# A change to a kernel

A Trainium2 kernel in raw Bass. Each change is traced through the code before it is run; then its result is given, and at the end why.

## The inputs

The reference program's inputs, by name, type and shape:

~~~text
x: float32 [64, 64, 256]
ctx_2048: float32 [64, 64, 256]
L0_xattn_Wg: float32 [32, 64]
L0_xattn_bg: float32 [32]
L0_xattn_Wtheta: float32 [32, 64]
L0_xattn_btheta: float32 [32]
L0_xattn_Wphi: float32 [32, 64]
L0_xattn_bphi: float32 [32]
L0_xattn_Wz: float32 [64, 32]
L0_xattn_bz: float32 [64]
L0_xattn_gamma: float32 [64]
L0_xattn_beta: float32 [64]
L1_xattn_ln1_w: float32 [256]
L1_xattn_ln1_b: float32 [256]
L1_xattn_ln2_w: float32 [256]
L1_xattn_ln2_b: float32 [256]
L1_xattn_maa_x: float32 [256]
L1_xattn_maa_w1: float32 [256, 160]
L1_xattn_maa_w2: float32 [5, 32, 256]
L1_xattn_maa_stack: float32 [5, 256]
L1_xattn_time_decay: float32 [256]
L1_xattn_decay_w1: float32 [256, 64]
L1_xattn_decay_w2: float32 [64, 256]
L1_xattn_faaaa: float32 [32, 8]
L1_xattn_Wr: float32 [256, 256]
L1_xattn_Wk: float32 [256, 256]
L1_xattn_Wv: float32 [256, 256]
L1_xattn_Wg: float32 [256, 256]
L1_xattn_Wo: float32 [256, 256]
L1_xattn_gn_w: float32 [256]
L1_xattn_gn_b: float32 [256]
L1_xattn_ffn_maa_k: float32 [256]
L1_xattn_ffn_maa_r: float32 [256]
L1_xattn_ffn_Wk: float32 [256, 256]
L1_xattn_ffn_Wr: float32 [256, 256]
L1_xattn_ffn_Wv: float32 [256, 256]
~~~

## The kernel

This version passes the check below. Parts that the changes do not touch are left out, as marked.

~~~python
from contextlib import ExitStack
import concourse.bass as bass
from concourse import mybir
F32 = mybir.dt.float32
ALU = mybir.AluOpType
ACT = mybir.ActivationFunctionType
AX = mybir.AxisListType
P = 128
WARM_0, WARM_1, WARM_A, WARM_B, WARM_C, WARM_D = 8, 2, 2, 2, 6, 17
B, C, T, CI = 64, 64, 256, 32
L, E, H, S = C, T, 32, 8
EPS = 1e-5
PAIRS = B // 2
QUADS = B // 4
NB = 8
CHUNKS = B // NB
TOK = NB * L
TILES = TOK // P
EC = E // P
L1 = L + 1
# ... lines 21 to 24 left out
WR, WK, WV, WG, WO, FK, FR, FV = range(8)
C_PROD, C_SELF, C_ONES, C_AVG, C_HALF, C_ID = 0, 8, 9, 10, 11, 12
ONES, AVG, HALF, ID = 0, 1, 2, 3
def wait(eng, sem, value):
    if isinstance(value, int) and value <= 0:
        return
    eng.wait_ge(sem, value)
def wait_apart(nc, dve, sem, value, spare):
    dve.wait_ge(sem, value)
    if not isinstance(value, int):
        nc.vector.memset(spare, 0.0)
def keep_warm(nc, lhs, rhs, bank, count):
    for _ in range(count):
        nc.tensor.matmul(bank[:, 0:T], lhs, rhs, start=True, stop=True)
def attention(nc, sem, t, d):
# ... lines 40 to 54 left out
    def inside(pi):
        return not isinstance(pi, int) or 0 <= pi < PAIRS
    ctx = ExitStack()
    with ctx:
# ... lines 59 to 82 left out
        def _(sp):
# ... lines 84 to 87 left out
            for dst, src in ((wg, d["Wg"]), (wzT, d["WzT"]), (bg, d["bg"]), (bz, d["bz"]), (bth, d["bth"]),
                             (bph[2 * CI:4 * CI, :], d["bph"])):
                sp.dma_start(dst[:, :], src).then_inc(s_w, 16)
# ... lines 91 to 103 left out
        def _(pool):
# ... lines 105 to 107 left out
            for dst, src in ((t["cst"][:, ONES:ID, :], d["cst"][:, C_ONES:C_ID, :]), (t["vec"], d["vec"]), (t["bnv"], d["bnv"]), (t["wsq"][:, 0:WO], d["wsq"][:, 0:WO]), (t["wsq"][:, FK:], d["wsq"][:, FK:]), (t["w1"], d["w1"]),
                             (t["w2"], d["w2"][0:P, :]), (t["dw1"], d["dw1"]), (t["s0"], d["s0"]),
                             (t["prev1"], d["prev1"]), (t["prev0"], d["prev0"])):
                pool.dma_start(dst[(slice(None),) * len(dst.shape)], src).then_inc(t["s_late"], 16)
            pool.dma_start(t["low_w"][0:MIX, :], d["w2"][P:P + MIX, :]).then_inc(t["s_late"], 16)
            pool.dma_start(t["low_w"][DEC:2 * DEC, :], d["dw2"]).then_inc(t["s_late"], 16)
            for e in range(S):
                rows = slice(HH * e, HH * e + HH)
                pool.dma_start(t["wsq"][rows, WO, :, :], d["wsq"][e:P:S, WO, :, :]).then_inc(t["s_late"], 16)
                pool.dma_start(t["gn_eh"][rows, :, :], d["vec"][e:P:S, GNW:GNB + 1, :]).then_inc(t["s_late"], 16)
            pool.wait_ge(t["s_late"], 16 * LATE)
            pool.wait_ge(s_cst, 16)
            first = t["cst"][:, ONES, 0:P:S]
            wv = t["wsq"][:, WV, :, :].rearrange("p c (g e) -> p (c g) e", e=S)
            wg = t["wsq"][:, WG, :, :].rearrange("p c (o h e) -> p (c o) h e", o=EC, e=S)
            s0 = t["s0"]
            idn = ident.rearrange("p (e h) -> p e h", e=S)
            nc.gpsimd.memset(t["pick"][:, :, :], 0.0).then_inc(s_pick, 1)
            nc.gpsimd.tensor_copy(t["turn_eh"][:, :, :], ident.rearrange("p (h e) -> p e h", e=S)).then_inc(s_pick, 1)
# ... lines 127 to 129 left out
            nc.gpsimd.tensor_copy(wg_eh[:, :, :].rearrange("p a (e h) -> p a h e", e=S), wg).then_inc(s_pick, 1)
# ... lines 131 to 134 left out
            for w_, at in ((2, 9), (1, 12)):
# ... lines 136 to 138 left out
                pool.wait_ge(s_pick, at + 3)
            nc.gpsimd.tensor_scalar(sum_v[:, :, 0], sum_v[:, :, 0], 1.0 / S, 1.0, ALU.mult, ALU.mult).then_inc(s_pick, 1)
            nc.gpsimd.tensor_scalar(sum_s[:, :, 0, :], sum_s[:, :, 0, :], 1.0 / S, 1.0, ALU.mult, ALU.mult).then_inc(s_pick, 1)
            nc.gpsimd.tensor_scalar(t["avg_eh"][:, :, :], sum_i[:, 0:1, :].broadcast_to([P, S, HH]), 1.0 / S, 1.0, ALU.mult, ALU.mult).then_inc(s_pick, 1)
            pool.wait_ge(s_pick, 18)
            nc.gpsimd.tensor_tensor(wv, wv, sum_v[:, :, 0:1].broadcast_to([P, EC * H, S]), ALU.subtract).then_inc(s_pick, 1)
            nc.gpsimd.tensor_tensor(s0[:, :, :, :], s0[:, :, :, :], sum_s[:, :, 0:1, :].broadcast_to([P, 2, S, B]), ALU.subtract).then_inc(s_pick, 1)
# ... lines 146 to 271 left out
        def _(dve):
# ... lines 273 to 276 left out
            def scale(pi, p, e):
# ... lines 278 to 281 left out
                for i in range(2):
                    nc.vector.tensor_scalar(pr[b][:, i, :], pr[b][:, i, :], ri[b][:, i:i + 1], None, ALU.mult).then_inc(s_scl, 1)
# ... lines 284 to 312 left out
            nc.vector.tensor_scalar(bgb[:, :], ones[:, :], bg[:, 0:1], None, ALU.mult).then_inc(s_bgb, 1)
# ... lines 314 to 322 left out
def norm_params(nc, sem, t):
# ... lines 324 to 326 left out
    with ctx:
# ... lines 328 to 352 left out
        def _(dve):
# ... lines 354 to 359 left out
            nc.vector.tensor_tensor(mv[:, 5:6], mv[:, 3:4], mv[:, 3:4], ALU.mult).then_inc(s_dev, 1)
# ... lines 361 to 366 left out
            nc.vector.tensor_tensor(t["bna"][:, :], mv[:, 6:7], t["bnv"][:, 0:1], ALU.mult).then_inc(s_par, 1)
            dve.wait_ge(s_par, 1)
            nc.vector.tensor_tensor(mv[:, 7:8], mv[:, 2:3], t["bna"][:, :], ALU.mult).then_inc(s_par, 1)
# ... lines 370 to 372 left out
def rwkv(nc, sem, t, d, out):
    wyz, cst, vec, wsq, low_w, xr_in = t["wyz"], t["cst"], t["vec"], t["wsq"], t["low_w"], t["x_chunk"]
    ident, ones_head, pick, gn_eh = cst[:, ID, :], cst[:, ONES, :], t["pick"], t["gn_eh"]
    turn_eh, avg_head = (t[x][:, :, :].rearrange("p e h -> p (e h)") for x in ("turn_eh", "avg_eh"))
    def col(v, c):
        return vec[:, v, c:c + 1]
    x_in, x_biased, z_ready = t["x_in"], sem("x_biased"), sem("z_ready")
    st1, mv1_s, ln1_var, ln1_rstd, zn_ready = sem("ln1_stats"), sem("ln1_moments"), sem("ln1_var"), sem("ln1_rstd"), sem("zn_ready")
    xn_ready, xprev, sx_ready, xm_ready = sem("xn_ready"), sem("xprev_ready"), sem("sx_ready"), sem("xm_ready")
    mix_tanh, mod_ready, x5_ready = sem("mix_tanh"), sem("modulated"), sem("x5_ready")
    dec_tanh, dec_done, dec_exp, w_ready = sem("decay_tanh"), sem("decay_done"), sem("decay_exp"), sem("w_ready")
    v_ready, k_ready, r_ready, gate_ready = sem("v_ready"), sem("k_ready"), sem("r_ready"), sem("gate_ready")
    a_done = sem("a_matmuls_done")
    v_spread = [sem("v_spread_0"), sem("v_spread_1")]
    ruk_ready, head_sum, bonus_ready = sem("ruk_ready"), sem("head_sum_done"), sem("bonus_ready")
    kv_ready, col_ready, scanned, prod_ready, prod_used, att_done = sem("kv_ready"), sem("col_ready"), sem("scanned"), sem("prod_ready"), sem("prod_used"), sem("att_done")
    att_copied, att_sq, var_ln, gn_rstd, gn_scaled, ag_ready = sem("att_copied"), sem("att_squared"), sem("var_ln"), sem("gn_rstd"), sem("att_scaled"), sem("att_gated")
    x1_ready, st2, mv2_s, ln2_var, ln2_rstd, zn2_ready = sem("x1_ready"), sem("ln2_stats"), sem("ln2_moments"), sem("ln2_var"), sem("ln2_rstd"), sem("zn2_ready")
    xn2_ready, xprev2, sx2_ready, xk_ready, xr_ready = sem("xn2_ready"), sem("xprev2_ready"), sem("sx2_ready"), sem("xk_ready"), sem("xr_ready")
# ... lines 392 to 399 stand in the diff
              "dec1": (dec_tanh, 1, 1), "h0": (bonus_ready, 1, 2), "h1": (bonus_ready, 2, 2),
              "v0": (v_ready, 1, 2), "v1": (v_ready, 2, 2), "k0": (k_ready, 1, 2), "k1": (k_ready, 2, 2),
              "r0": (r_ready, 1, 2), "r1": (r_ready, 2, 2), "g0": (gate_ready, 1, 2), "g1": (gate_ready, 2, 2)}
    for j in range(5):
        A_READ[f"w{j}a"], A_READ[f"w{j}b"] = (mod_ready, 2 * j + 1, 10), (mod_ready, 2 * j + 2, 10)
    NA, NA_COUNT = len(A_ORDER), len(A_COUNT)
    C_ORDER = ["var0", "var1", "o0", "o1", "T0", "T1", "k0", "k1", "r0", "r1", "v0", "v1"]
    C_READ = {"var0": (var_ln, 1, 2), "var1": (var_ln, 2, 2), "o0": (x1_ready, 1, 2), "o1": (x1_ready, 2, 2),
              "T0": (xn2_ready, 1, 2), "T1": (xn2_ready, 2, 2), "k0": (relu_ready, 1, 2), "k1": (relu_ready, 2, 2),
              "r0": (rr_ready, 1, 2), "r1": (rr_ready, 2, 2), "v0": (y_mid, 1, 2), "v1": (y_mid, 2, 2)}
    NC = len(C_ORDER)
    MIX_OF = [1, 2, 0, 3, 4]
    X5_READ_BY = ["dec1", "v1", "k1", "r1", "g1"]
    ctx = ExitStack()
    with ctx:
# ... lines 415 to 425 left out
        sx = sb("sx", [P, EC * NB, L])
        sx2 = sb("sx2", [P, EC * NB, L])
# ... lines 428 to 430 left out
        x5 = [sb(f"x5_{i}", [P, EC * NB, L]) for i in range(2)]
# ... lines 432 to 435 left out
        vb = [sb(f"vb_{h}", [P, S, TOK]) for h in range(2)]
        st = [sb(f"state_{q}", [P, 4, NB, L]) for q in range(2)]
        attc = sb("attc", [P, 2, TOK])
        bon = [sb(f"bonus_{h}", [P, TOK]) for h in range(2)]
# ... lines 440 to 443 left out
        kk = sb("kk", [P, EC, TOK])
        abank = [pb(f"ps_a{i}") for i in range(3)]
        cbank = [pb(f"ps_c{i}") for i in range(2)]
        w = [pb(f"ps_w{h}") for h in range(2)]
        att = pb("ps_att")
        block = ctx.enter_context(nc.Block())
        def bt(ap):
            return ap.rearrange("p (b t) -> p b t", t=L)
        def ab(name):
            return abank[A_ORDER.index(name) % 3]
        def wide(ap):
            return bt(ap).rearrange("p b (a t) -> p a b t", a=1).broadcast_to([P, 4, NB, L])
        def cb(name):
            return cbank[C_ORDER.index(name) % 2]
# ... lines 458 to 463 stand in the diff
        @block.sync
        def _(sp):
            def load_x(n):
                wait(sp, z_ready, n)
                sp.dma_start(xr_in[:, :, :], d["x"][bass.ds(n * TILES, TILES)].rearrange("a p f -> p a f")).then_inc(x_in, 16)
            def spread_v(n, h):
                sp.wait_ge(v_ready, n * 2 + h + 1)
                wait(sp, prod_used, n * 4 + 2 * h - 2)
                for i in range(S):
                    sp.dma_start(vb[h][i:P:S, :, :], v[h][:, :]).then_inc(v_spread[h], 16)
            def store(n):
                sp.wait_ge(out_ready, n * 2 + 2)
                sp.dma_start(out[bass.ds(n * TILES, TILES)].rearrange("a p f -> p a f"), y).then_inc(stored, 16)
            def body(n, c=True, a=True, x=True):
# ... lines 478 to 496 left out
        def _(pool):
            def rstd(n, var_sem, sem_out, src, dst):
                pool.wait_ge(var_sem, n * 2 + 2)
                nc.gpsimd.tensor_tensor(dst[:, 0, :], src[:, 0, :], t["mhalf"][:, :], ALU.pow).then_inc(sem_out, 1)
                pool.wait_ge(sem_out, n * 2 + 1)
                nc.gpsimd.tensor_tensor(dst[:, 1, :], src[:, 1, :], dst[:, 0, :], ALU.mult).then_inc(sem_out, 1)
            def prev(n, shift_sem, sem_out, src, dst):
                wait(pool, shift_sem, n)
                for c in range(EC):
                    nc.gpsimd.tensor_copy(dst[:, NB * c:NB * c + NB, 0], src[:, c, bass.ds(n * NB, NB)]).then_inc(sem_out, 1)
            def b_kv(n, p, h, q):
                if q == 0:
                    pool.wait_ge(v_spread[h], n * 16 * S + 16 * S)
                    pool.wait_ge(k_ready, n * 2 + h + 1)
                src = vb[h][:, q:S:2, :].rearrange("p e (b t) -> p e b t", t=L)
                wait(pool, prod_ready, n * 4 + 2 * h + q - 1)
                nc.gpsimd.tensor_tensor(st[q][:, :, :, 1:L], src[:, :, :, 0:L - 1], wide(k[p][h][:, :])[:, :, :, 0:L - 1],
                                        ALU.mult).then_inc(kv_ready, 1)
            def add_x(n, j):
                pool.wait_ge(mod_ready, n * 10 + 2 * j + 2)
                nc.gpsimd.tensor_tensor(x5[j % 2][:, :, :], x5[j % 2][:, :, :], xn[:, :, 1:L1], ALU.add).then_inc(x5_ready, 1)
            def body(n, p, a=True, b=True, c=True, z=True):
                q = 1 - p
                if a:
# ... lines 521 to 553 stand in the diff
                body(n + 1, 0)
            body(CHUNKS - 3, 1)
            body(CHUNKS - 2, 0, z=False)
            body(CHUNKS - 1, 1, a=False, z=False)
            body(CHUNKS, 0, a=False, b=False, z=False)
        @block.tensor
        def _(pe):
            def warm(count):
                keep_warm(nc, ident, cst[:, 0:2, :].rearrange("p a b -> p (a b)"), att, count)
            def a_bank(n, name):
# ... lines 564 to 573 stand in the diff
                g = C_ORDER.index(name)
                s, i, count = C_READ[C_ORDER[g - 2]]
                if s is y_mid:
                    pe.wait_ge(s, n * count + i)
                else:
                    pe.wait_ge(s, n * count + i)
                return cbank[g % 2]
            def turn(src, bank_of, n, c):
                bank = bank_of(n, f"T{c}")
                for m in range(TILES):
                    mm = nc.tensor.transpose(bank[:, P * m:P * m + P], src[:, E * m + P * c:E * m + P * c + P], ident)
                return mm
            def project(bank, weight, src, o):
                for c in range(EC):
                    mm = nc.tensor.matmul(bank[:, :], wsq[:, weight, c, P * o:P * o + P], src(c), start=(c == 0), stop=(c == EC - 1))
                return mm
            def a_turn(n):
                pe.wait_ge(zn_ready, n * TILES + TILES)
                for c in range(EC):
                    turn(zn, a_bank, n, c).then_inc(a_done, 1)
            def a_mix(n):
                pe.wait_ge(xm_ready, n * 2 + 2)
                for name, lo, hi in (("m0", 0, P), ("m1", P, P + MIX)):
                    bank = a_bank(n, name)
                    for c in range(EC):
                        mm = nc.tensor.matmul(bank[0:hi - lo, :], t["w1"][:, c, lo:hi], xm[:, TOK * c:TOK * c + TOK],
                                              start=(c == 0), stop=(c == EC - 1))
                    mm.then_inc(a_done, 1)
            def a_mod(n, j):
                i = MIX_OF[j]
                pe.wait_ge(mix_tanh, n * 2 + (2 if i == 4 else 1))
                for c, name in enumerate((f"w{j}a", f"w{j}b")):
                    bank = a_bank(n, name)
                    if i < 4:
                        lhs, rhs = t["w2"][MIX * i:MIX * i + MIX, P * c:P * c + P], t1[MIX * i:MIX * i + MIX, :]
                    else:
                        lhs, rhs = low_w[0:MIX, P * c:P * c + P], low_t[0:MIX, :]
                    nc.tensor.matmul(bank[:, :], lhs, rhs, start=True, stop=True).then_inc(a_done, 1)
            def x5_half(j):
                return lambda c: x5[j % 2][:, NB * c:NB * c + NB, :].rearrange("p b t -> p (b t)")
            def a_dec1(n):
                pe.wait_ge(x5_ready, n * 5 + 1)
                bank = a_bank(n, "dec1")
                for c in range(EC):
                    mm = nc.tensor.matmul(bank[DEC:2 * DEC, :], t["dw1"][:, c, :], x5_half(0)(c), start=(c == 0), stop=(c == EC - 1))
                mm.then_inc(a_done, 1)
            def a_dec2(n, h):
                pe.wait_ge(dec_tanh, n + 1)
                wait(pe, scanned, (n - 1) * 16 + 8 * h + 8)
                nc.tensor.matmul(bt(w[h][:, :])[:, :, 1:L], low_w[DEC:2 * DEC, P * h:P * h + P],
                                 bt(low_t[DEC:2 * DEC, :])[:, :, 0:L - 1], start=True, stop=True).then_inc(dec_done, 1)
            def a_proj(n, j, letter, weight):
                pe.wait_ge(x5_ready, n * 5 + j + 1)
                for o in range(EC):
# ... lines 628 to 640 stand in the diff
                    wait(pe, att_copied, n * 2 + h)
                for i in range(4):
                    mm = nc.tensor.matmul(att[32 * i:32 * i + 32, :], pick[:, q, :], vb[h][:, 2 * i + q, :],
                                          start=(q == 0), stop=False)
                mm.then_inc(prod_used, 1)
            def b_bonus(n, h):
                pe.wait_ge(bonus_ready, n * 2 + h + 1)
                nc.tensor.matmul(att[:, :], turn_eh, bon[h][:, :], start=False, stop=True).then_inc(att_done, 1)
            def c_var(n):
                for h in range(2):
                    pe.wait_ge(att_sq, n * 2 + h + 1)
                    nc.tensor.matmul(c_bank(n, f"var{h}")[:, :], avg_head, sq[h][:, :], start=True, stop=True).then_inc(c_done, 1)
            def rows(n, name, lhs, weight):
                i = int(name[1])
                bank = c_bank(n, name)
                for m in range(2):
                    for c in range(EC):
                        lo = P * (2 * i + m)
                        mm = nc.tensor.matmul(bank[:, E * m:E * m + E], lhs(c)[:, lo:lo + P], wsq[:, weight, c, :],
                                              start=(c == 0), stop=(c == EC - 1))
                mm.then_inc(c_done, 1)
            def c_out(n):
                pe.wait_ge(ag_ready, n * 2 + 2)
                for i in range(2):
                    bank = c_bank(n, f"o{i}")
                    for m in range(2):
                        lo = P * (2 * i + m)
                        z = wyz[:, bass.ds(n * TILES + 2 * i + m, 1), :].rearrange("p a f -> p (a f)")
                        nc.tensor.matmul(bank[:, E * m:E * m + E], ident, z, start=True, stop=False)
                        for c in range(EC):
                            mm = nc.tensor.matmul(bank[:, E * m:E * m + E], ag[:, c, lo:lo + P], wsq[:, WO, c, :],
                                                  start=False, stop=(c == EC - 1))
                    mm.then_inc(c_done, 1)
            def c_turn(n):
                pe.wait_ge(zn2_ready, n * TILES + TILES)
                for c in range(EC):
                    turn(zn2, c_bank, n, c).then_inc(c_done, 1)
            def c_key(n):
                pe.wait_ge(xk_ready, n * 2 + 2)
                for o in range(EC):
                    project(c_bank(n, f"k{o}"), FK, lambda c: zn2[:, TOK * c:TOK * c + TOK], o).then_inc(c_done, 1)
            def c_recept(n):
                pe.wait_ge(xr_ready, n * 2 + 2)
                rows(n, "r0", lambda c: xrr[:, c, :], FR)
                rows(n, "r1", lambda c: xrr[:, c, :], FR)
            def c_value(n):
                pe.wait_ge(kk_ready, n * 2 + 2)
# ... lines 688 to 709 stand in the diff
                    b_reduce(n, 0, 0)
                if a:
                    a_mod(n + 1, 2)
                    a_dec1(n + 1)
# ... lines 714 to 738 stand in the diff
                if a:
                    a_dec2(n + 1, 1)
            warm(WARM_D)
            a_turn(0)
            warm(9)
            a_mix(0)
            a_mod(0, 0)
            warm(2)
            a_mod(0, 1)
            warm(1)
            a_mod(0, 2)
            a_dec1(0)
            warm(2)
            a_dec2(0, 0)
            a_dec2(0, 1)
# ... lines 754 to 768 stand in the diff
            b_reduce(0, 0, 1)
            b_bonus(0, 0)
            a_dec2(1, 0)
# ... lines 772 to 780 stand in the diff
            with pe.Fori(1, CHUNKS - 2, 2) as n:
                body(n)
                body(n + 1)
            c_var(CHUNKS - 2)
            a_proj(CHUNKS - 1, 4, "g", WG)
            b_head_sum(CHUNKS - 1, 0)
            c_out(CHUNKS - 2)
            b_reduce(CHUNKS - 1, 0, 0)
            b_head_sum(CHUNKS - 1, 1)
            b_reduce(CHUNKS - 1, 0, 1)
            b_bonus(CHUNKS - 1, 0)
            c_turn(CHUNKS - 2)
            b_reduce(CHUNKS - 1, 1, 0)
            c_key(CHUNKS - 2)
            c_recept(CHUNKS - 2)
            c_value(CHUNKS - 2)
            b_reduce(CHUNKS - 1, 1, 1)
            b_bonus(CHUNKS - 1, 1)
# ... lines 799 to 803 left out
            c_turn(CHUNKS - 1)
# ... lines 805 to 809 left out
        def _(act):
# ... lines 811 to 813 left out
            def state_column(n, h, q):
                part = 2 * h + q
                wait(act, prod_ready, n * 4 + part - 1)
                nc.scalar.activation(st[q][:, :, :, 0], t["s0"][:, h, q:S:2, bass.ds(n * NB, NB)], ACT.Copy).then_inc(col_ready, 1)
            def normalise(n, s_rstd, rsb, dst, s_out):
                act.wait_ge(s_rstd, n * 2 + 2)
                if not isinstance(n, int):
# ... lines 821 to 828 left out
            def a_xn(n):
                wait(act, x5_ready, n * 5)
                for c in range(EC):
                    act.wait_ge(a_done, a_at(n, f"T{c}"))
                    nc.scalar.activation(xn[:, NB * c:NB * c + NB, 1:L1], bt(ab(f"T{c}")[:, :]), ACT.Identity,
                                         bias=col(LN1B, c), scale=col(LN1W, c)).then_inc(xn_ready, 1)
            def a_tanh(n):
                act.wait_ge(a_done, a_at(n, "m0"))
                nc.scalar.activation(t1[:, :], ab("m0")[:, :], ACT.Tanh).then_inc(mix_tanh, 1)
                act.wait_ge(a_done, a_at(n, "m1"))
                nc.scalar.activation(low_t[0:MIX, :], ab("m1")[0:MIX, :], ACT.Tanh).then_inc(mix_tanh, 1)
            def a_dec(n):
                act.wait_ge(a_done, a_at(n, "dec1"))
                wait(act, dec_done, n * 2)
                nc.scalar.activation(low_t[DEC:2 * DEC, :], ab("dec1")[DEC:2 * DEC, :], ACT.Tanh).then_inc(dec_tanh, 1)
            def a_w(n, h):
                wh = bt(w[h][:, :])[:, :, 1:L]
# ... lines 846 to 849 left out
            def a_copy(n, letter, dst, sem_out):
                for h in range(2):
                    act.wait_ge(a_done, a_at(n, f"{letter}{h}"))
                    if letter == "v":
                        wait(act, bonus_ready, (n - 1) * 2 + h + 1)
                        wait(act, v_spread[h], n * 16 * S)
                    nc.scalar.activation(dst[h][:, :], ab(f"{letter}{h}")[:, :], ACT.Copy).then_inc(sem_out, 1)
            def a_gate(n, p):
                for h in range(2):
                    act.wait_ge(a_done, a_at(n, f"g{h}"))
                    nc.scalar.activation(gate[p][h][:, :], ab(f"g{h}")[:, :], ACT.Silu).then_inc(gate_ready, 1)
# ... lines 861 to 880 left out
            def c_xn2(n):
                for c in range(EC):
                    act.wait_ge(c_done, c_at(n, f"T{c}"))
                    nc.scalar.activation(xn2[:, NB * c:NB * c + NB, 1:L1], bt(cb(f"T{c}")[:, :]), ACT.Identity,
                                         bias=col(LN2B, c), scale=col(LN2W, c)).then_inc(xn2_ready, 1)
            def c_kk(n):
                for c in range(EC):
                    act.wait_ge(c_done, c_at(n, f"k{c}"))
                    nc.scalar.activation(kk[:, c, :], cb(f"k{c}")[:, :], ACT.Relu).then_inc(relu_ready, 1)
                for c in range(EC):
                    act.wait_ge(relu_ready, n * 2 + c + 1)
                    nc.scalar.activation(kk[:, c, :], kk[:, c, :], ACT.Square).then_inc(kk_ready, 1)
            def c_rr(n):
                for i in range(2):
                    act.wait_ge(c_done, c_at(n, f"r{i}"))
                    nc.scalar.activation(rr[:, 2 * i:2 * i + 2, :], cb(f"r{i}")[:, :].rearrange("p (m f) -> p m f", m=2),
# ... lines 897 to 906 stand in the diff
                    state_column(n, 0, 1)
                    if a:
                        a_w(n, 1)
                if a:
                    a_tanh(n + 1)
                if z:
                    a_bias(n + 2)
                if c:
                    c_x1(n - 1)
                if a:
                    a_dec(n + 1)
                if b:
                    state_column(n, 1, 0)
                if c:
# ... lines 921 to 932 stand in the diff
                    state_column(n, 1, 1)
                if c:
                    c_rr(n - 1)
                if z:
                    a_norm(n + 2)
                if a:
                    a_copy(n + 1, "k", k[q], k_ready)
                    state_column(n + 1, 0, 0)
                    a_copy(n + 1, "r", r[q], r_ready)
                if b:
                    b_att(n, 1)
                    c_square(n, 1)
            act.wait_ge(init_done, 3)
            a_bias(0)
            state_column(0, 0, 0)
            state_column(0, 0, 1)
            a_norm(0)
            a_xn(0)
            a_bias(1)
            a_tanh(0)
            a_dec(0)
            a_w(0, 0)
            a_w(0, 1)
            a_copy(0, "v", v, v_ready)
# ... lines 957 to 964 stand in the diff
            a_dec(1)
            b_att(0, 0)
            a_w(1, 0)
            a_copy(1, "v", v, v_ready)
            c_square(0, 0)
            state_column(0, 1, 1)
            a_norm(2)
            a_copy(1, "k", k[1], k_ready)
            state_column(1, 0, 0)
            a_copy(1, "r", r[1], r_ready)
            b_att(0, 1)
            c_square(0, 1)
            with act.Fori(1, CHUNKS - 4, 2) as n:
                body(n, 1)
# ... lines 979 to 989 left out
            c_xn2(CHUNKS - 2)
# ... lines 991 to 998 left out
        def _(dve):
            def moments(n, src_sem, src_at, stb, mvb, veb, s_st, s_mv, s_var):
# ... lines 1001 to 1008 left out
                nc.vector.tensor_scalar(veb[:, 1, :], mvb[:, :, 0], -1.0, None, ALU.mult).then_inc(s_var, 1)
            def a_z(n):
                dve.wait_ge(x_biased, n + 1)
                z = wyz[:, bass.ds(n * TILES, TILES), :]
                nc.vector.scalar_tensor_tensor(z, z, t["bna"][:, 0:1], xr_in[:, :, :], ALU.mult, ALU.add).then_inc(z_ready, 1)
                moments(n, z_ready, n + 1, st1b, mv1, ve1, st1, mv1_s, ln1_var)
            def a_shift(n):
                dve.wait_ge(xn_ready, n * 2 + 2)
                dve.wait_ge(xprev, n * 2 + 2)
                nc.vector.tensor_tensor(sx[:, :, :], xn[:, :, 0:L], xn[:, :, 1:L1], ALU.subtract).then_inc(sx_ready, 1)
                dve.wait_ge(sx_ready, n + 1)
                for c in range(EC):
                    nc.vector.scalar_tensor_tensor(bt(xm[:, TOK * c:TOK * c + TOK]), sx[:, NB * c:NB * c + NB, :], col(MAAX, c),
                                                   xn[:, NB * c:NB * c + NB, 1:L1], ALU.mult, ALU.add).then_inc(xm_ready, 1)
            def a_mod(n, j):
                wait(dve, a_done, a_at(n, X5_READ_BY[j - 2]) if j >= 2 else a_at(n - 1, X5_READ_BY[4 - j]))
                for c, name in enumerate((f"w{j}a", f"w{j}b")):
                    dve.wait_ge(a_done, a_at(n, name))
                    nc.vector.scalar_tensor_tensor(x5[j % 2][:, NB * c:NB * c + NB, :], bt(ab(name)[:, :]), col(STK0 + MIX_OF[j], c),
                                                   sx[:, NB * c:NB * c + NB, :], ALU.add, ALU.mult).then_inc(mod_ready, 1)
            def b_ruk(n, p):
                for h in range(2):
                    dve.wait_ge(k_ready, n * 2 + h + 1)
                    dve.wait_ge(r_ready, n * 2 + h + 1)
                    wait(dve, att_done, n * 2 + h - 1)
                    nc.vector.scalar_tensor_tensor(bon[h][:, :], r[p][h][:, :], col(BONUS, h), k[p][h][:, :], ALU.mult, ALU.mult).then_inc(ruk_ready, 1)
            def b_bonus(n, h):
# ... lines 1036 to 1041 stand in the diff
                if q == 0:
                    dve.wait_ge(w_ready, n * 2 + h + 1)
                dve.wait_ge(kv_ready, n * 4 + part + 1)
                dve.wait_ge(col_ready, n * 4 + part + 1)
                for i in range(4):
                    row = st[q][:, i, :, :].rearrange("p b t -> p (b t)")
                    nc.vector.tensor_tensor_scan(row, w[h][:, :], row, 0.0,
                                                 ALU.mult, ALU.add).then_inc(scanned, 1)
                if q == 0:
                    dve.wait_ge(r_ready, n * 2 + h + 1)
                dve.wait_ge(scanned, n * 16 + 4 * part + 4)
                nc.vector.tensor_tensor(src, st[q][:, :, :, :], wide(r[p][h][:, :]), ALU.mult).then_inc(prod_ready, 1)
            def c_gn(n, p):
                for h in range(2):
                    dve.wait_ge(gn_rstd, n * 2 + h + 1)
                    nc.vector.scalar_tensor_tensor(ag[:, h, :], attc[:, h, :], gn_eh[:, 0, h:h + 1], sq[h][:, :], ALU.mult, ALU.mult).then_inc(gn_scaled, 1)
                for h in range(2):
                    dve.wait_ge(gn_scaled, n * 2 + h + 1)
                    dve.wait_ge(gate_ready, n * 2 + h + 1)
                    nc.vector.scalar_tensor_tensor(ag[:, h, :], ag[:, h, :], gn_eh[:, 1, h:h + 1], gate[p][h][:, :], ALU.add, ALU.mult).then_inc(ag_ready, 1)
            def c_x1(n):
                moments(n, x1_ready, n * 2 + 2, st2b, mv2, ve2, st2, mv2_s, ln2_var)
            def c_shift(n):
# ... lines 1065 to 1067 left out
                nc.vector.tensor_tensor(sx2[:, :, :], xn2[:, :, 0:L], xn2[:, :, 1:L1], ALU.subtract).then_inc(sx2_ready, 1)
                dve.wait_ge(sx2_ready, n + 1)
                for dst, v_, s_out in ((lambda c: zn2[:, TOK * c:TOK * c + TOK], FMK, xk_ready), (lambda c: xrr[:, c, :], FMR, xr_ready)):
                    for c in range(EC):
                        nc.vector.scalar_tensor_tensor(bt(dst(c)), sx2[:, NB * c:NB * c + NB, :], col(v_, c),
                                                       xn2[:, NB * c:NB * c + NB, 1:L1], ALU.mult, ALU.add).then_inc(s_out, 1)
            def c_final(n):
                for i in range(2):
                    dve.wait_ge(rr_ready, n * 2 + i + 1)
                    dve.wait_ge(c_done, c_at(n, f"v{i}"))
                    if i == 0:
                        dve.wait_ge(xr_ready, n * 2 + 2)
                    nc.vector.scalar_tensor_tensor(y[:, 2 * i:2 * i + 2, :], rr[:, 2 * i:2 * i + 2, :], 1.0,
                                                   cb(f"v{i}")[:, :].rearrange("p (m f) -> p m f", m=2), ALU.add, ALU.mult).then_inc(y_mid, 1)
                for i in range(2):
                    dve.wait_ge(y_mid, n * 2 + i + 3)
                    nc.vector.scalar_tensor_tensor(y[:, 2 * i:2 * i + 2, :], y[:, 2 * i:2 * i + 2, :], 0.5,
                                                   wyz[:, bass.ds(n * TILES + 2 * i, 2), :], ALU.mult, ALU.add).then_inc(out_ready, 1)
# ... lines 1086 to 1121 stand in the diff
                if a:
                    a_mod(n + 1, 4)
            nc.vector.memset(eps[:, 0:1], EPS).then_inc(init_done, 1)
            for h in range(2):
                nc.vector.memset(bt(w[h][:, :])[:, :, 0], 0.0).then_inc(init_done, 1)
            dve.sem_inc(y_mid, 2)
            dve.sem_inc(stored, 16)
            dve.wait_ge(init_done, 3)
            a_z(0)
            a_shift(0)
            a_z(1)
            for j in range(5):
                a_mod(0, j)
            body(0, 0, c=False)
            with dve.Fori(1, CHUNKS - 4, 2) as n:
                body(n, 1)
# ... lines 1138 to 1152 stand in the diff
def program(nc, d, out):
    ctx = ExitStack()
    with ctx:
        def sb(name, shape):
            return ctx.enter_context(nc.sbuf_tensor(name, shape, F32))
        def sem(name):
            return ctx.enter_context(nc.semaphore(name))
        t = {
            "wyz": sb("wyz", [P, PAIRS, T]),
            "stats": sb("stats", [P, PAIRS, 6]),
            "cst": sb("cst", [P, 4, P]),
            "vec": sb("vec", [P, 16, EC]),
            "bnv": sb("bnv", [P, 2]),
            "wsq": sb("wsq", [P, 8, EC, E]),
# ... lines 1167 to 1170 left out
            "s0": sb("s0", [P, 2, S, B]),
# ... lines 1172 to 1178 left out
            "turn_eh": sb("turn_eh", [P, S, HH]),
            "avg_eh": sb("avg_eh", [P, S, HH]),
# ... lines 1181 to 1187 left out
def _constants():
    import numpy as np
    i = np.arange(P)
    same_head = (i[:, None] // S == i[None, :] // S).astype(np.float32)
    out = np.zeros((13, P, P), np.float32)
    for e in range(S):
        out[C_PROD + e] = same_head * ((i[None, :] % S == e).astype(np.float32) - 1.0 / S)
    out[C_SELF] = np.eye(P, dtype=np.float32) - same_head / S
    out[C_ONES] = same_head
    out[C_AVG] = same_head / S
# ... lines 1198 to 1200 left out
def kernel(**inputs):
# ... lines 1202 to 1213 left out
    arrays = {
# ... lines 1215 to 1228 left out
        "s0": ctx[:, 2:2 + S, :].reshape(B, 2, P, S).transpose(2, 1, 3, 0),
# ... lines 1230 to 1242 left out
~~~

## The check

Each version is built for the chip and then run in the instruction-level simulator with its race detector on. The run must end, and the outputs must be finite and agree with the reference within bounds. A version can fail by a data race, a semaphore race, a deadlock, NaN or inf, wrong values, a read of memory that it has not written, or a refusal by the build. The simulator fills memory that was never written with NaN and refuses most reads of bytes that still belong to an earlier tile.

## Change 1, to the kernel above

~~~diff
--- before.py
+++ after.py
@@ -392,8 +392,8 @@
     relu_ready, kk_ready, rr_ready, y_mid, out_ready, stored = sem("relu_ready"), sem("kk_ready"), sem("rr_ready"), sem("y_mid"), sem("out_ready"), sem("out_stored")
     c_done = sem("c_matmuls_done")
     init_done = sem("init_done")
-    A_ORDER = ["g0", "g1", "T0", "T1", "m0", "m1", "h0", "w0a", "w0b", "h1", "w1a", "w1b", "w2a", "w2b", "dec1",
-               "v0", "v1", "w3a", "w3b", "k0", "k1", "w4a", "w4b", "r0", "r1"]
+    A_ORDER = ["T0", "T1", "g0", "g1", "h0", "h1", "m0", "m1", "w0a", "w0b", "w1a", "w1b", "w2a", "w2b", "dec1",
+               "v0", "v1", "w3a", "w3b", "k0", "k1", "r0", "r1", "w4a", "w4b"]
     OWN = ("g0", "g1", "h0", "h1")
     A_COUNT = [x for x in A_ORDER if x not in ("h0", "h1")]
     A_READ = {"T0": (xn_ready, 1, 2), "T1": (xn_ready, 2, 2), "m0": (mix_tanh, 1, 2), "m1": (mix_tanh, 2, 2),
@@ -458,6 +458,10 @@
         def a_body(n, name):
             return n if name in OWN else n - 1
         def a_at(n, name):
+            if isinstance(n, int) and n == 0 and name in ("T0", "T1"):
+                return A_COUNT.index(name) + 1
+            if isinstance(n, int) and n == CHUNKS - 1 and name in OWN:
+                return (n + 1) * NA_COUNT - 2 + A_COUNT.index(name) - 1
             return (a_body(n, name) + 1) * NA_COUNT - 2 + A_COUNT.index(name) + 1
         def c_at(n, name):
             return n * NC + C_ORDER.index(name) + 1
@@ -521,33 +525,25 @@
                     prev(n + 1, sx_ready, xprev, t["prev1"], xn)
                 if c:
                     prev(n - 1, sx2_ready, xprev2, t["prev0"], xn2)
-                if b:
-                    b_kv(n, p, 0, 1)
                 if a:
                     add_x(n + 1, 0)
-                if b:
-                    b_kv(n, p, 1, 0)
                 if a:
                     add_x(n + 1, 1)
                 if c:
                     rstd(n - 1, ln2_var, ln2_rstd, ve2, rs2)
                 if a:
                     add_x(n + 1, 2)
-                if b:
-                    b_kv(n, p, 1, 1)
                 if a:
                     add_x(n + 1, 3)
                 if z:
                     rstd(n + 2, ln1_var, ln1_rstd, ve1, rs1)
                 if a:
-                    b_kv(n + 1, q, 0, 0)
                     add_x(n + 1, 4)
             rstd(0, ln1_var, ln1_rstd, ve1, rs1)
             prev(0, sx_ready, xprev, t["prev1"], xn)
             rstd(1, ln1_var, ln1_rstd, ve1, rs1)
             for j in range(5):
                 add_x(0, j)
-            b_kv(0, 0, 0, 0)
             body(0, 0, c=False)
             with pool.Fori(1, CHUNKS - 4, 2) as n:
                 body(n, 1)
@@ -564,10 +560,11 @@
                 g = A_ORDER.index(name)
                 first = isinstance(n, int) and n == 0 and name not in OWN
                 same = [i for i in range(NA) if i % 3 == g % 3 and not (first and A_ORDER[i] in OWN)]
-                at = same.index(g)
-                before = A_ORDER[same[at - 1]]
+                last = isinstance(n, int) and n == CHUNKS - 1 and name in OWN
+                here = [i for i in same if i < g and not (last and A_ORDER[i] not in OWN)]
+                before = A_ORDER[here[-1] if here else same[-1]]
                 s, i, count = A_READ[before]
-                in_body = a_body(n, name) if at else a_body(n, name) - 1
+                in_body = a_body(n, name) if here else a_body(n, name) - 1
                 wait(pe, s, (in_body if before in OWN else in_body + 1) * count + i)
                 return abank[g % 3]
             def c_bank(n, name):
@@ -628,13 +625,7 @@
                     project(a_bank(n, f"{letter}{o}"), weight, x5_half(j), o).then_inc(a_done, 1)
             def b_head_sum(n, h):
                 pe.wait_ge(ruk_ready, n * 2 + h + 1)
-                if isinstance(n, int) and n == CHUNKS - 1:
-                    pe.wait_ge(gate_ready, n * 2 + 2)
-                    wait(pe, bonus_ready, n * 2 + h)
-                    bank = ab(f"h{h}")
-                else:
-                    bank = a_bank(n, f"h{h}")
-                nc.tensor.matmul(bank[:, :], ones_head, bon[h][:, :], start=True, stop=True).then_inc(head_sum, 1)
+                nc.tensor.matmul(a_bank(n, f"h{h}")[:, :], ones_head, bon[h][:, :], start=True, stop=True).then_inc(head_sum, 1)
             def b_reduce(n, h, q):
                 pe.wait_ge(prod_ready, n * 4 + 2 * h + q + 1)
                 if q == 0:
@@ -688,22 +679,20 @@
                 rows(n, "v0", lambda c: kk[:, c, :], FV)
                 rows(n, "v1", lambda c: kk[:, c, :], FV)
             def body(n, a=True, b=True, c=True):
+                if a:
+                    a_turn(n + 1)
                 if b:
                     a_proj(n, 4, "g", WG)
-                if a:
-                    a_turn(n + 1)
                 if c:
                     c_var(n - 1)
+                if b:
+                    b_head_sum(n, 0)
+                    b_head_sum(n, 1)
                 if a:
                     a_mix(n + 1)
-                if b:
-                    b_head_sum(n, 0)
-                if a:
                     a_mod(n + 1, 0)
                 if c:
                     c_out(n - 1)
-                if b:
-                    b_head_sum(n, 1)
                 if a:
                     a_mod(n + 1, 1)
                 if b:
@@ -714,25 +703,24 @@
                 if b:
                     b_reduce(n, 0, 1)
                     b_bonus(n, 0)
-                if c:
-                    c_turn(n - 1)
                 if a:
                     a_dec2(n + 1, 0)
                     a_proj(n + 1, 1, "v", WV)
                 if c:
+                    c_turn(n - 1)
+                if a:
+                    a_mod(n + 1, 3)
+                if c:
                     c_key(n - 1)
-                if a:
-                    a_mod(n + 1, 3)
-                if c:
                     c_recept(n - 1)
                     c_value(n - 1)
                 if a:
                     a_proj(n + 1, 2, "k", WK)
+                if b:
+                    b_reduce(n, 1, 0)
+                if a:
+                    a_proj(n + 1, 3, "r", WR)
                     a_mod(n + 1, 4)
-                if b:
-                    b_reduce(n, 1, 0)
-                if a:
-                    a_proj(n + 1, 3, "r", WR)
                 if b:
                     b_reduce(n, 1, 1)
                     b_bonus(n, 1)
@@ -754,15 +742,15 @@
             a_proj(0, 1, "v", WV)
             a_mod(0, 3)
             a_proj(0, 2, "k", WK)
+            a_proj(0, 3, "r", WR)
             a_mod(0, 4)
-            a_proj(0, 3, "r", WR)
+            a_turn(1)
             a_proj(0, 4, "g", WG)
-            a_turn(1)
+            b_head_sum(0, 0)
+            b_head_sum(0, 1)
             b_reduce(0, 0, 0)
             a_mix(1)
-            b_head_sum(0, 0)
             a_mod(1, 0)
-            b_head_sum(0, 1)
             a_mod(1, 1)
             a_mod(1, 2)
             a_dec1(1)
@@ -772,9 +760,9 @@
             a_proj(1, 1, "v", WV)
             a_mod(1, 3)
             a_proj(1, 2, "k", WK)
+            b_reduce(0, 1, 0)
+            a_proj(1, 3, "r", WR)
             a_mod(1, 4)
-            a_proj(1, 3, "r", WR)
-            b_reduce(0, 1, 0)
             b_reduce(0, 1, 1)
             b_bonus(0, 1)
             a_dec2(1, 1)
@@ -897,10 +885,10 @@
                                          ACT.Tanh, scale=0.5).then_inc(rr_ready, 1)
             def body(n, p, a=True, b=True, c=True, z=True):
                 q = 1 - p
+                if a:
+                    a_xn(n + 1)
                 if b:
                     a_gate(n, p)
-                if a:
-                    a_xn(n + 1)
                 if c:
                     c_rstd(n - 1)
                 if b:
@@ -921,12 +909,11 @@
                     c_norm(n - 1)
                 if b:
                     b_att(n, 0)
-                if c:
-                    c_xn2(n - 1)
                 if a:
                     a_w(n + 1, 0)
                     a_copy(n + 1, "v", v, v_ready)
                 if c:
+                    c_xn2(n - 1)
                     c_kk(n - 1)
                 if b:
                     c_square(n, 0)
@@ -957,8 +944,8 @@
             a_norm(1)
             a_copy(0, "k", k[0], k_ready)
             a_copy(0, "r", r[0], r_ready)
+            a_xn(1)
             a_gate(0, 0)
-            a_xn(1)
             a_tanh(1)
             a_bias(2)
             state_column(0, 1, 0)
@@ -1036,6 +1023,14 @@
                 dve.wait_ge(head_sum, n * 2 + h + 1)
                 dve.wait_ge(v_ready, n * 2 + h + 1)
                 nc.vector.tensor_tensor(bon[h][:, :], ab(f"h{h}")[:, :], v[h][:, :], ALU.mult).then_inc(bonus_ready, 1)
+            def b_kv(n, p, h, q):
+                if q == 0:
+                    dve.wait_ge(v_spread[h], n * 16 * S + 16 * S)
+                    dve.wait_ge(k_ready, n * 2 + h + 1)
+                src = vb[h][:, q:S:2, :].rearrange("p e (b t) -> p e b t", t=L)
+                wait(dve, prod_ready, n * 4 + 2 * h + q - 1)
+                nc.vector.tensor_tensor(st[q][:, :, :, 1:L], src[:, :, :, 0:L - 1], wide(k[p][h][:, :])[:, :, :, 0:L - 1],
+                                        ALU.mult).then_inc(kv_ready, 1)
             def b_scan(n, p, h, q):
                 part = 2 * h + q
                 src = vb[h][:, q:S:2, :].rearrange("p e (b t) -> p e b t", t=L)
@@ -1086,36 +1081,39 @@
             def body(n, p, a=True, b=True, c=True, z=True):
                 q = 1 - p
                 if b:
+                    b_kv(n, p, 0, 0)
                     b_scan(n, p, 0, 0)
+                if b:
+                    b_ruk(n, p)
                 if a:
                     a_shift(n + 1)
                 if b:
-                    b_ruk(n, p)
+                    b_bonus(n, 0)
+                    b_bonus(n, 1)
                 if c:
                     c_gn(n - 1, q)
-                if b:
-                    b_bonus(n, 0)
                 if a:
                     a_mod(n + 1, 0)
                 if b:
+                    b_kv(n, p, 0, 1)
                     b_scan(n, p, 0, 1)
                 if a:
                     a_mod(n + 1, 1)
                 if c:
                     c_x1(n - 1)
-                if b:
-                    b_bonus(n, 1)
                 if a:
                     a_mod(n + 1, 2)
+                if b:
+                    b_kv(n, p, 1, 0)
+                    b_scan(n, p, 1, 0)
                 if c:
                     c_shift(n - 1)
-                if b:
-                    b_scan(n, p, 1, 0)
                 if a:
                     a_mod(n + 1, 3)
                 if z:
                     a_z(n + 2)
                 if b:
+                    b_kv(n, p, 1, 1)
                     b_scan(n, p, 1, 1)
                 if c:
                     c_final(n - 1)
@@ -1138,15 +1136,19 @@
                 body(n + 1, 0)
             body(CHUNKS - 3, 1)
             body(CHUNKS - 2, 0, z=False)
+            b_kv(CHUNKS - 1, 1, 0, 0)
             b_scan(CHUNKS - 1, 1, 0, 0)
             b_ruk(CHUNKS - 1, 1)
+            b_kv(CHUNKS - 1, 1, 0, 1)
             b_scan(CHUNKS - 1, 1, 0, 1)
             c_gn(CHUNKS - 2, 0)
             b_bonus(CHUNKS - 1, 0)
+            b_kv(CHUNKS - 1, 1, 1, 0)
             b_scan(CHUNKS - 1, 1, 1, 0)
             c_x1(CHUNKS - 2)
             b_bonus(CHUNKS - 1, 1)
             c_shift(CHUNKS - 2)
+            b_kv(CHUNKS - 1, 1, 1, 1)
             b_scan(CHUNKS - 1, 1, 1, 1)
             c_final(CHUNKS - 2)
             body(CHUNKS, CHUNKS % 2, a=False, b=False, z=False)
~~~

### Trace

1. The diff, in order.
- `A_ORDER` becomes T0 0, T1 1, g0 2, g1 3, h0 4, h1 5, m0 6, m1 7, w0a 8 ... w2b 13, dec1 14, v0 15, v1 16, w3a 17, w3b 18, k0 19, k1 20, r0 21, r1 22, w4a 23, w4b 24. Bank is index % 3.
- `a_at`: two integer special cases for the `a_done` counts.
- Pool: all `b_kv` calls dropped.
- `a_bank`: predecessor chosen through `here`, with a `last` case.
- `b_head_sum`: always takes `a_bank`.
- PE body and prologue: T before g, head sums together, r before mod 4, `c_turn` after v.
- ACT: `a_xn` before `a_gate`, `c_xn2` after the v copy.
- DVE: gains `b_kv` (writes `st[q]`, increments `kv_ready`) in body and epilogue; body reordered.

2. `a_done` counts. `A_COUNT` has 23 names: T0 0, T1 1, g0 2, g1 3, m0 4, ..., w4b 22. Chunk 0 issues T0, T1, then m0 with no g. The special case gives 1 and 2; `a_at(0,"m0")` = -2+5 = 3; `a_at(0,"w4b")` = 21. Then T0(1) = 23-2+1 = 22, T1(1) = 23, g0(0) = 24, g1(0) = 25, m0(1) = 26, which is PE's issue order. A middle trip adds 23 each time. At the end w4b(7) = 182, and no T(8) is issued, so g0(7) must be 183: 8*23-2+2-1 = 183, and g1 is 184. The counts agree.

3. Does `a_mod(0,0)` on DVE now wait for something unmet? `a_at(-1,"g1")` is -2+4 = 2, where it used to be 0. T1(0) supplies 2 and `a_shift(0)` already needed it, so nothing sticks. `a_at(-1,"r1")` is negative and `wait` skips it.

4. Bank waits, middle trip n.
- T0 waits w4b of n-1 and T1 waits r1 of n-1.
- g0(n), bank 2, has empty `here`: `mod_ready` 10n+9, its own w4a. g1(n), bank 0, waits T0(n+1): `xn_ready` 2(n+1)+1.
- h0, bank 1, waits T1(n+1); h1, bank 2, waits gate 2n+1 for g0.
- m0 waits g1's gate, m1 waits h0's bonus, w0a waits h1's bonus.
- Later names wait for index minus 3, as with w4b on r0.

Each is the real last reader of that bank.

5. Bank waits at the ends. At n = 0, `first` removes OWN names: m0 waits T0, m1 waits T1, w0a gives -1 and is skipped. At n = 7, `last` removes T: g0 waits 79 (w4a of chunk 7), g1 waits 80, h0 waits `r_ready` 16 (r1 of chunk 7), h1 waits `gate_ready` 15. Dropping the hand-written branch therefore loses no reader.

6. New DVE `b_kv`: who writes its inputs? `vb[h]` comes from the spread DMA, waited at `16 * S` more per chunk, the full increment that the Trainium skill requires of a DMA semaphore; `k[p][h]` comes from ACT under `k_ready`. The q = 1 calls follow q = 0 on the same queue. All operands are SBUF on VectorE at partition 0, so no quadrant difference. Each call still has three free dimensions (4, 8, 63).

7. Same-engine hazards. The Trainium skill warns that the drain does not make a VectorE read-after-write safe without a semaphore. `b_scan` keeps `dve.wait_ge(kv_ready, n * 4 + part + 1)` before reading `st[q]` and before overwriting `vb`. Overwriting `st[q]` waits `prod_ready` 4n+part-1, the product two parts back: skipped for parts 0 and 1 of chunk 0, then 1 and 2. ACT's column 0 lies outside `1:L`. `kv_ready` has one incrementing engine.

8. Can ACT overwrite `k[q]` for chunk n+1 while `b_kv(n-1,1,1)` still reads it? Pool order used to cover this. Now the scan's own `kv_ready` wait completes that read before `a_mod(n+1,2)`, and `mod_ready` leads through `x5_ready` to the k matmul and `a_done`. The chain holds. Pool's remaining `rstd` writes are ordered through `a_bias`/`a_z` and `c_x1`.

9. Does the reorder create a cycle between queues? In body n, `b_kv(0,0)` and the scan need only earlier-body k, r, w and v, the earlier-body state column (`col_ready`) and `prod_ready`. `b_ruk` precedes `a_shift`, so head sums can run; h0 needs `a_xn(n+1)`, which ACT now does before the gate. g1 needs T0 read: also before the gate. h1 needs gate g0, whose matmul is earlier. The bonuses then free m1 and w0a.

10. Later in the body: ACT `c_xn2(n-1)` now stands behind `a_copy(n+1,"v")`. v0 and v1 need mod 1 in x5 and mod 2 out of the banks, both before `c_shift(n-1)` on DVE; `c_turn` follows v on PE. Mod 3's w3b needs the v0 copy, already ahead. `c_value` needs `c_rr`, whose ACT predecessors need only `b_scan(0,1)`. w4b needs the r0 copy, behind `state_column(n+1,0,0)`, which needs `prod_ready` 4n+3 from the (1,0) scan; DVE does that before `a_mod(n+1,4)`. No cycle.

11. Prologue and epilogue. PE `a_turn(1)` needs w4b(0) read, done by DVE before `body(0)`; ACT's `a_xn(1)` needs `x5_ready` 5, from Pool's first loop. `b_reduce(0,1,0)` before r(1) needs the scan ahead of mod 3 and `b_att(0,0)`, both earlier. The DVE epilogue puts each kv before its scan, with p = 1. ACT's last gate call is left out; the integer branch suits a call with 7.

12. `bon[h]`: `b_ruk` waits `att_done`, and the bonus waits `head_sum` before overwriting. Ordered.

13. The riskiest new access is DVE's write of `st[q]` with its read of `k[p]`, closed by the `prod_ready` and `kv_ready` waits. The riskiest count is g at chunk 7, closed at 183. No step leaves a fault open, so a pass is forecast, with residual doubt for the unseen ACT epilogue and SP body.

Verdict before the run: it passes the check (chance of passing: 86 in 100).

### Result

The version passed the check. It also gave the right result on a Trainium2 chip.

## Why change 1 passed

A near version failed with a semaphore race:

~~~text
SemaphoreRace: Pool (I-1340) increments semaphore 164:kv_ready from 4 to 5 and is not ordered after DVE (I-3700)'s wait for it >= 4, which can be met by DVE (I-3698) (incremented it to 4) and also by this update: on hardware the wait may pass after either.
~~~

From that version to this one:

~~~diff
--- before.py
+++ after.py
@@ -526,10 +526,6 @@
                 if c:
                     prev(n - 1, sx2_ready, xprev2, t["prev0"], xn2)
-                if b:
-                    b_kv(n, p, 0, 1)
                 if a:
                     add_x(n + 1, 0)
-                if b:
-                    b_kv(n, p, 1, 0)
                 if a:
                     add_x(n + 1, 1)
@@ -543,5 +539,4 @@
                     rstd(n + 2, ln1_var, ln1_rstd, ve1, rs1)
                 if a:
-                    b_kv(n + 1, q, 0, 0)
                     add_x(n + 1, 4)
             rstd(0, ln1_var, ln1_rstd, ve1, rs1)
@@ -550,5 +545,4 @@
             for j in range(5):
                 add_x(0, j)
-            b_kv(0, 0, 0, 0)
             body(0, 0, c=False)
             with pool.Fori(1, CHUNKS - 4, 2) as n:
@@ -1088,4 +1082,5 @@
                 q = 1 - p
                 if b:
+                    b_kv(n, p, 0, 0)
                     b_scan(n, p, 0, 0)
                 if b:
@@ -1101,4 +1096,5 @@
                     a_mod(n + 1, 0)
                 if b:
+                    b_kv(n, p, 0, 1)
                     b_scan(n, p, 0, 1)
                 if a:
@@ -1109,4 +1105,5 @@
                     a_mod(n + 1, 2)
                 if b:
+                    b_kv(n, p, 1, 0)
                     b_scan(n, p, 1, 0)
                 if c:
@@ -1140,9 +1137,12 @@
             body(CHUNKS - 3, 1)
             body(CHUNKS - 2, 0, z=False)
+            b_kv(CHUNKS - 1, 1, 0, 0)
             b_scan(CHUNKS - 1, 1, 0, 0)
             b_ruk(CHUNKS - 1, 1)
+            b_kv(CHUNKS - 1, 1, 0, 1)
             b_scan(CHUNKS - 1, 1, 0, 1)
             c_gn(CHUNKS - 2, 0)
             b_bonus(CHUNKS - 1, 0)
+            b_kv(CHUNKS - 1, 1, 1, 0)
             b_scan(CHUNKS - 1, 1, 1, 0)
             c_x1(CHUNKS - 2)
~~~

The likeliest place to break was `kv_ready`, one counter that `b_scan` reads by value: `dve.wait_ge(kv_ready, n * 4 + part + 1)`. Where each part has its own threshold, as here, a total says which part is ready only if the increments come in part order. Here every `b_kv` stands on DVE directly before its `b_scan`, so each increment past a threshold comes after that threshold's wait on the same queue.

The near version's run shows the alternative. Its message names a Pool increment from 4 to 5 not ordered after DVE's wait for 4, itself met by a DVE increment to 4. Likely these are Pool's `b_kv(n + 1, q, 0, 0)` with n = 0, and DVE's `b_kv` and `b_scan` for chunk 0, part 3.

Besides `v_spread` and `k_ready` for chunk 1, Pool's call waits for `prod_ready` 4 + 0 - 1 = 3, which part 2's product supplies before DVE reaches part 3. Pool's increment could therefore meet the wait for 4 while DVE's own `st[1]` write was unfinished. This version drops that Pool call and places `b_kv(n, p, 0, 0)` on DVE.

The deciding rule is the message's: an increment that a wait did not count, but that could also meet it, must be ordered after that wait or after the increments that it counted. The message itself reports the missing ordering; which calls it concerns comes from the code.

The trace in hindsight. The forecast was right. Step 7 decided it: "`kv_ready` has one incrementing engine", with the scan's wait between successive parts. Its `prod_ready` values recount correctly, as do the `a_done` counts of step 2 (21, 182, 183, 184) and the chunk 7 waits of step 5 (79, 80, 16, 15).

Step 10 is false in "ACT predecessors need only `b_scan(0,1)`". `c_kk(n-1)` stands before `c_rr(n-1)` on ACT, and its matmul `c_key` waits `xk_ready` from `c_shift`, which DVE issues after `b_scan(n, p, 1, 0)`. There is still no cycle.

Step 11 rested on the left-out ACT epilogue; the pass settles that doubt for the simulator, and the chip run gave the right result.

To carry over. When calls that increment a counted semaphore move between engines, check that all of them move, or that each increment by the other engine is ordered after the earlier wait whose threshold it could meet, or after the increments which that wait counts.
